# A change to a kernel

A Trainium2 kernel in Tile. Each change is traced through the code before it is run; then its result is given, and at the end why.

## The inputs

From the reference program:

~~~python
kernel_name = 'mk_prb_d1_jaxref_r8_84e0dd'
~~~

The reference program's inputs, by name, type and shape:

~~~text
L0_attn_x: float32 [4, 512, 256]
L0_attn_Wq: float32 [256, 256]
L0_attn_Wk: float32 [64, 256]
L0_attn_Wv: float32 [64, 256]
L0_attn_Wp: float32 [256, 256]
L0_ffn_gate_w: float32 [16, 256]
L0_ffn_w_gate_up: float32 [16, 256, 352]
L0_ffn_w_down: float32 [16, 176, 256]
L0_ffn_shared_gate_up: float32 [256, 704]
L0_ffn_shared_down: float32 [352, 256]
~~~

## The kernel

This version passes the check below.

~~~python
from contextlib import ExitStack
import numpy as np
import concourse.bass as bass
import concourse.tile as tile
from concourse import mybir
from concourse._compat import with_exitstack
from concourse.masks import make_identity, make_upper_triangular
F32 = mybir.dt.float32
I32 = mybir.dt.int32
U32 = mybir.dt.uint32
AF = mybir.ActivationFunctionType
ALU = mybir.AluOpType
AX = mybir.AxisListType
P = 128
B, T, H = 4, 512, 256
NT = T // P
NTT = B * NT
NH = H // P
G, C, D = 4, 4, 16
SLOT = 32
HEADS = G * C + G
NQK = HEADS * D
NV = G * D
E, TOPK, I = 16, 2, 176
IH = I // 2
SI = 2 * I
SK = -(-SI // P)
NPROJ = NQK + NV + E
NB = (B * T * TOPK - E) // P + E
EPS = 1e-5
MASKED = -1e30
@with_exitstack
def tile_attn_moe_block(
    ctx: ExitStack, tc: tile.TileContext, x, w_in, w_p, w_gu, w_d, w_sg, w_su, w_sd, cos, sin, out
):
    nc = tc.nc
    const = ctx.enter_context(tc.tile_pool(name="const", bufs=1))
    sb = ctx.enter_context(tc.tile_pool(name="sb", bufs=2))
    dram = ctx.enter_context(tc.tile_pool(name="dram", bufs=1, space=bass.MemoryType.DRAM))
    psum = ctx.enter_context(tc.tile_pool(name="psum", bufs=7, space=bass.MemoryType.PSUM))
    psum_a = ctx.enter_context(tc.tile_pool(name="psum_a", bufs=1, space=bass.MemoryType.PSUM))
    def bank(name):
        return psum.tile([P, T], F32, tag="bank", name=name)
    xn = []
    for b in range(B):
        t = const.tile([P, NT, H], F32, name=f"xn_{b}")
        nc.sync.dma_start(out=t, in_=x[b].rearrange("(t p) h -> p t h", p=P))
        xn.append(t)
        if b == 0:
            w_in_sb = const.tile([P, NH, NPROJ], F32, name="w_in_sb")
            nc.scalar.dma_start(out=w_in_sb, in_=w_in.rearrange("(c p) n -> p c n", p=P))
    cos_sb = const.tile([P, NT, D], F32, name="cos_sb")
    nc.scalar.dma_start(out=cos_sb, in_=cos.rearrange("(t p) d -> p t d", p=P))
    sin_sb = const.tile([P, NT, D], F32, name="sin_sb")
    nc.scalar.dma_start(out=sin_sb, in_=sin.rearrange("(t p) d -> p t d", p=P))
    zeros = const.tile([P, H], F32, name="zeros")
    nc.vector.memset(zeros, 0.0)
    x_d = dram.tile([NB * P, H], F32, name="x_d")
    y_d = dram.tile([NB * P, H], F32, name="y_d")
    nc.sync.dma_start(
        out=x_d.rearrange("(p k) h -> p k h", p=P),
        in_=zeros.unsqueeze(1).to_broadcast([P, NB, H]),
    )
    w_sg_sb = const.tile([P, NH, SI], F32, name="w_sg_sb")
    nc.sync.dma_start(out=w_sg_sb, in_=w_sg.rearrange("(c p) n -> p c n", p=P))
    w_su_sb = const.tile([P, NH, SI], F32, name="w_su_sb")
    nc.sync.dma_start(out=w_su_sb, in_=w_su.rearrange("(c p) n -> p c n", p=P))
    w_sd_sb = const.tile([P, SK, H], F32, name="w_sd_sb")
    for k in range(SK):
        m = min(P, SI - k * P)
        nc.sync.dma_start(out=w_sd_sb[:m, k, :], in_=w_sd[k * P : k * P + m, :])
    w_p_sb = const.tile([P, NH, H], F32, name="w_p_sb")
    nc.sync.dma_start(out=w_p_sb, in_=w_p.rearrange("c p n -> p c n"))
    w_gu_sb = const.tile([P, NH, E * SI], F32, name="w_gu_sb")
    for c in range(NH):
        nc.sync.dma_start(out=w_gu_sb[:, c, :], in_=w_gu[c * P : (c + 1) * P, :])
    ident = const.tile([P, P], F32, name="ident")
    make_identity(nc, ident)
    before = const.tile([P, P], F32, name="before")
    make_upper_triangular(nc, before, val=1.0, diag=False)
    ones = const.tile([P, P], F32, name="ones")
    nc.gpsimd.memset(ones, 1.0)
    mask = const.tile([P, T], F32, name="mask")
    nc.gpsimd.memset(mask, 0.0)
    nc.gpsimd.affine_select(
        out=mask[:, T - P :],
        in_=mask[:, T - P :],
        compare_op=ALU.is_ge,
        fill=MASKED,
        base=0,
        pattern=[[-1, P]],
        channel_multiplier=1,
    )
    minus_half = const.tile([P, NT], F32, name="minus_half")
    nc.gpsimd.memset(minus_half, -0.5)
    def counted(name, shape, pattern):
        whole = const.tile([P, *shape], I32, name=f"{name}_i")
        nc.gpsimd.iota(whole, pattern=pattern, base=0, channel_multiplier=0)
        t = const.tile([P, *shape], F32, name=name)
        nc.gpsimd.tensor_copy(t, whole)
        return t
    places = counted("places", [E], [[1, E]])
    filled = counted("filled", [E], [[P, E]])
    blocks = counted("blocks", [NB], [[1, NB]])
    earlier = const.tile([P, E, E], F32, name="earlier")
    nc.gpsimd.memset(earlier, 1.0)
    nc.gpsimd.affine_select(
        out=earlier,
        in_=earlier,
        compare_op=ALU.is_gt,
        fill=0.0,
        base=0,
        pattern=[[1, E], [-1, E]],
        channel_multiplier=0,
    )
    qk_pad, v_pad = [], []
    for n in range(3):
        t = const.tile([P, HEADS, SLOT], F32, name=f"qk_pad_{n}")
        nc.gpsimd.memset(t, 0.0)
        nc.gpsimd.memset(t[:, C * G :, D : D + 1], 1.0)
        qk_pad.append(t)
    for n in range(2):
        t = const.tile([P, NT, G, SLOT], F32, name=f"v_pad_{n}")
        nc.gpsimd.memset(t, 0.0)
        nc.gpsimd.memset(t[:, :, :, D : D + 1], 0.5)
        v_pad.append(t)
    xnT = const.tile([P, NH, B * T], F32, name="xnT")
    picks = const.tile([P, TOPK, NTT, E], F32, name="picks")
    share = const.tile([P, TOPK, NTT], F32, name="share")
    rank = psum_a.tile([P, T], F32, tag="av", name="rank")
    def route(b):
        xt = xn[b]
        mv = sb.tile([P, NT, 2], F32, tag="mv", name=f"mv_{b}")
        for t in range(NT):
            st = sb.tile([P, 6], F32, tag="st", name=f"st_{b}_{t}")
            nc.vector.bn_stats(st, xt[:, t, :])
            nc.vector.bn_aggr(mv[:, t, :], st)
        rstd = sb.tile([P, NT], F32, tag="rstd", name=f"rstd_{b}")
        nc.vector.tensor_scalar(rstd, mv[:, :, 1], EPS, None, ALU.add)
        nc.gpsimd.tensor_tensor(rstd, rstd, minus_half, ALU.pow)
        for t in range(NT):
            nc.vector.tensor_scalar(
                xt[:, t, :], xt[:, t, :], mv[:, t, 0:1], rstd[:, t : t + 1], ALU.subtract, ALU.mult
            )
        for c in range(NH):
            tp = bank(f"xnT_ps_{b}_{c}")
            for t in range(NT):
                nc.tensor.transpose(tp[:, t * P : (t + 1) * P], xt[:, t, c * P : (c + 1) * P], ident)
            nc.scalar.copy(xnT[:, c, b * T : (b + 1) * T], tp)
        lg = bank(f"lg_{b}")[:, : NT * E].rearrange("p (t e) -> p t e", e=E)
        for t in range(NT):
            for c in range(NH):
                nc.tensor.matmul(
                    lg[:, t, :],
                    xnT[:, c, b * T + t * P : b * T + (t + 1) * P],
                    w_in_sb[:, c, NQK + NV :],
                    start=(c == 0),
                    stop=(c == NH - 1),
                )
        top = sb.tile([P, NT], F32, tag="top", name=f"top_{b}")
        nc.vector.tensor_reduce(top, lg, AX.X, ALU.max)
        sc = sb.tile([P, NT, E], F32, tag="sc", name=f"sc_{b}")
        nc.vector.tensor_tensor(sc, lg, top.unsqueeze(2).to_broadcast([P, NT, E]), ALU.subtract)
        nc.scalar.activation(sc, sc, AF.Exp)
        den = sb.tile([P, NT], F32, tag="den", name=f"den_{b}")
        nc.vector.tensor_reduce(den, sc, AX.X, ALU.add)
        nc.vector.reciprocal(den, den)
        nc.vector.tensor_tensor(sc, sc, den.unsqueeze(2).to_broadcast([P, NT, E]), ALU.mult)
        best = sb.tile([P, NT, 8], F32, tag="best", name=f"best_{b}")
        place = sb.tile([P, NT, 8], U32, tag="place", name=f"place_{b}")
        for t in range(NT):
            nc.vector.max(best[:, t, :], sc[:, t, :])
            nc.vector.max_index(place[:, t, :], best[:, t, :], sc[:, t, :])
        placed = sb.tile([P, NT, TOPK], F32, tag="placed", name=f"placed_{b}")
        nc.vector.tensor_copy(placed, place[:, :, :TOPK])
        tiles = slice(b * NT, (b + 1) * NT)
        for k in range(TOPK):
            nc.vector.tensor_tensor(
                picks[:, k, tiles, :],
                placed[:, :, k : k + 1].to_broadcast([P, NT, E]),
                places.unsqueeze(1).to_broadcast([P, NT, E]),
                ALU.is_equal,
            )
            nc.vector.tensor_scalar(share[:, k, tiles], best[:, :, k], 0.5, None, ALU.mult)
        both = sb.tile([P, NT, E], F32, tag="both", name=f"both_{b}")
        nc.vector.tensor_tensor(both, picks[:, 0, tiles, :], picks[:, 1, tiles, :], ALU.add)
        nc.tensor.matmul(
            rank[:, b * NT * E : (b + 1) * NT * E],
            before,
            both.rearrange("p t e -> p (t e)"),
            start=(b == 0),
            stop=False,
            skip_group_check=True,
        )
        for t in range(NT):
            n = NTT - (b * NT + t)
            nc.tensor.matmul(
                rank[:, (NTT + 1 - n) * E : (NTT + 1) * E].rearrange("p (n e) -> p n e", e=E),
                ones,
                both[:, t : t + 1, :].to_broadcast([P, n, E]),
                start=False,
                stop=(b == B - 1 and t == NT - 1),
                skip_group_check=True,
            )
    slot = const.tile([P, TOPK, NTT], I32, name="slot")
    owner = const.tile([P, NB], I32, name="owner")
    def dispatch():
        held = sb.tile([P, E, E], F32, tag="held", bufs=1, name="held_0")
        nc.vector.tensor_tensor(
            held,
            rank[:, NTT * E : (NTT + 1) * E].unsqueeze(2).to_broadcast([P, E, E]),
            filled.unsqueeze(1).to_broadcast([P, E, E]),
            ALU.is_gt,
        )
        n_of = sb.tile([P, E], F32, tag="n_of", bufs=1, name="n_of")
        nc.vector.tensor_reduce(n_of, held, AX.X, ALU.add)
        held = sb.tile([P, E, E], F32, tag="held", bufs=1, name="held_1")
        nc.vector.tensor_tensor(
            held, n_of.unsqueeze(1).to_broadcast([P, E, E]), earlier, ALU.mult
        )
        first = sb.tile([P, E], F32, tag="first", bufs=1, name="first")
        nc.vector.tensor_reduce(first, held, AX.X, ALU.add)
        row = sb.tile([P, NTT, E], F32, tag="row", bufs=1, name="row")
        nc.vector.scalar_tensor_tensor(
            out=row,
            in0=first.unsqueeze(1).to_broadcast([P, NTT, E]),
            scalar=float(P),
            in1=rank[:, : NTT * E].rearrange("p (t e) -> p t e", e=E),
            op0=ALU.mult,
            op1=ALU.add,
        )
        own = sb.tile([P, TOPK, NTT, E], F32, tag="b2k", bufs=2, name="own")
        nc.vector.tensor_tensor(
            own.rearrange("p k t e -> p k (t e)"),
            row.rearrange("p t e -> p (t e)").unsqueeze(1).to_broadcast([P, TOPK, NTT * E]),
            picks.rearrange("p k t e -> p k (t e)"),
            ALU.mult,
        )
        slot_f = sb.tile([P, TOPK, NTT], F32, tag="slot_f", bufs=1, name="slot_f")
        nc.vector.tensor_reduce(slot_f, own, AX.X, ALU.add)
        nc.vector.tensor_copy(slot, slot_f)
        for t in range(NTT):
            for k in range(TOPK):
                put = nc.gpsimd.indirect_dma_start(
                    out=x_d,
                    out_offset=bass.IndirectOffsetOnAxis(ap=slot[:, k, t : t + 1], axis=0),
                    in_=xn[t // NT][:, t % NT, :],
                    in_offset=None,
                )
                tc.declare_no_dep(put.ins, group="scatter", reason="all rows are different")
                tc.add_to_no_dep_group("scatter", put.ins)
        last = sb.tile([P, E], F32, tag="last", bufs=1, name="last")
        nc.vector.tensor_tensor(last, first, n_of, ALU.add)
        past = sb.tile([P, NB, E], F32, tag="past", bufs=1, name="past")
        nc.vector.tensor_tensor(
            past,
            last.unsqueeze(1).to_broadcast([P, NB, E]),
            blocks.unsqueeze(2).to_broadcast([P, NB, E]),
            ALU.is_le,
        )
        owner_f = sb.tile([P, NB], F32, tag="owner_f", bufs=1, name="owner_f")
        nc.vector.tensor_reduce(owner_f, past, AX.X, ALU.add)
        nc.vector.tensor_scalar(owner_f, owner_f, float(E - 1), None, ALU.min)
        nc.vector.tensor_copy(owner, owner_f)
    def batch(b):
        return dict(
            b=b, kT=sb.tile([P, T], F32, tag="kT", name=f"kT_{b}"), v=v_pad[b % 2], qk={}, qT={}
        )
    def q_turned(s, i, nm):
        qk = s["qk"][i]
        tq = bank(f"{nm}_ps_{s['b']}_{i}")
        for c in range(C):
            nc.tensor.transpose(
                tq[:, c * P : (c + 1) * P],
                qk[:, c * G : (c + 1) * G, :].rearrange("p g s -> p (g s)"),
                ident,
            )
        qT = sb.tile([P, C, P], F32, tag="qT", bufs=3, name=f"{nm}_{s['b']}_{i}")
        nc.scalar.copy(qT, tq.rearrange("p (c q) -> p c q", c=C))
        s["qT"][i] = qT
    def project(s, t):
        b = s["b"]
        half = D // 2
        pj = bank(f"proj_{b}_{t}")
        for c in range(NH):
            nc.tensor.matmul(
                pj[:, : NQK + NV],
                xnT[:, c, b * T + t * P : b * T + (t + 1) * P],
                w_in_sb[:, c, : NQK + NV],
                start=(c == 0),
                stop=(c == NH - 1),
            )
        heads = pj[:, :NQK].rearrange("p (h d) -> p h d", d=D)
        straight = sb.tile([P, HEADS, D], F32, tag="straight", name=f"straight_{b}_{t}")
        nc.vector.tensor_tensor(
            straight, heads, cos_sb[:, t : t + 1, :].to_broadcast([P, HEADS, D]), ALU.mult
        )
        crossed = sb.tile([P, HEADS, D], F32, tag="crossed", name=f"crossed_{b}_{t}")
        for h in range(2):
            nc.vector.tensor_tensor(
                crossed[:, :, h * half : (h + 1) * half],
                heads[:, :, (1 - h) * half : (2 - h) * half],
                sin_sb[:, t : t + 1, h * half : (h + 1) * half].to_broadcast([P, HEADS, half]),
                ALU.mult,
            )
        nc.scalar.copy(
            s["v"][:, t, :, :D], pj[:, NQK : NQK + NV].rearrange("p (g d) -> p g d", d=D)
        )
        qk = qk_pad[(b * NT + t) % len(qk_pad)]
        nc.vector.tensor_tensor(qk[:, :, :D], straight, crossed, ALU.add)
        s["qk"][t] = qk
        q_turned(s, t, "qT")
        tk = bank(f"kT_ps_{b}_{t}")
        nc.tensor.transpose(tk[:, :P], qk[:, C * G :, :].rearrange("p g s -> p (g s)"), ident)
        nc.scalar.copy(s["kT"][:, t * P : (t + 1) * P], tk[:, :P])
    def maxima(s, i, c):
        b, w = s["b"], (i + 1) * P
        scs = []
        for g in range(G):
            rows = slice(g * SLOT, g * SLOT + D)
            scs.append(bank(f"sc_{b}_{i}_{c}_{g}"))
            nc.tensor.matmul(
                scs[-1][:, :w], s["qT"][i][rows, c, :], s["kT"][rows, :w], start=True, stop=True
            )
        for g in range(G):
            junk = sb.tile([P, T], F32, tag="junk", bufs=1, name=f"junk_{b}_{i}_{c}_{g}")
            nc.vector.tensor_tensor_reduce(
                out=junk[:, :w],
                in0=scs[g][:, :w],
                in1=mask[:, T - w :],
                scale=-1.0,
                scalar=3e38,
                op0=ALU.add,
                op1=ALU.min,
                accum_out=s["qk"][i][:, c * G + g, D : D + 1],
            )
    def weights(s, i, j):
        b = s["b"]
        pr = sb.tile([P, G, T], F32, tag="pr", bufs=3, name=f"pr_{b}_{i}_{j}")
        sts = []
        for g in range(G):
            rows = slice(g * SLOT, g * SLOT + D + 1)
            sts.append(bank(f"st_{b}_{i}_{j}_{g}"))
            nc.tensor.matmul(
                sts[-1],
                s["kT"][rows, j * P : (j + 1) * P],
                s["qT"][i][rows, :, :].rearrange("p c q -> p (c q)"),
                start=True,
                stop=True,
            )
        for g in range(G):
            nc.scalar.activation(pr[:, g, :], sts[g], AF.Exp, scale=1.0 / D**0.5)
        if j == i:
            nc.gpsimd.affine_select(
                out=pr,
                in_=pr,
                compare_op=ALU.is_ge,
                fill=0.0,
                base=0,
                pattern=[[0, G * C], [1, P]],
                channel_multiplier=-1,
            )
        return pr
    def values(s, i, j, pr, start, stop):
        if start:
            s["av"] = psum_a.tile([P, T], F32, tag="av", name=f"av_{s['b']}_{i}")
        for g in range(G):
            nc.tensor.matmul(
                s["av"][g * SLOT : (g + 1) * SLOT, :],
                s["v"][:, j, g, :],
                pr[:, g, :],
                start=start,
                stop=stop,
            )
    def normalise(s, i):
        b = s["b"]
        avs = sb.tile([P, T], F32, tag="b2k", bufs=2, name=f"avs_{b}_{i}")
        nc.scalar.copy(avs, s["av"])
        tp = bank(f"avT_{b}_{i}")
        for c in range(C):
            nc.tensor.transpose(tp[:, c * P : (c + 1) * P], avs[:, c * P : (c + 1) * P], ident)
        sums = tp.rearrange("p (h s) -> p h s", s=SLOT)
        den = sb.tile([P, C * G], F32, tag="pden", name=f"pden_{b}_{i}")
        nc.vector.reciprocal(den, sums[:, :, D])
        attn = sb.tile([P, C * G, D], F32, tag="attn", name=f"attn_{b}_{i}")
        nc.vector.tensor_tensor(
            attn, sums[:, :, :D], den.unsqueeze(2).to_broadcast([P, C * G, D]), ALU.mult
        )
        ta = bank(f"attnT_ps_{b}_{i}")
        flat = attn.rearrange("p h d -> p (h d)")
        for k in range(NH):
            nc.tensor.transpose(ta[:, k * P : (k + 1) * P], flat[:, k * P : (k + 1) * P], ident)
        attnT = sb.tile([P, NH, P], F32, tag="attnT", name=f"attnT_{b}_{i}")
        nc.scalar.copy(attnT.rearrange("p k t -> p (k t)"), ta[:, :H])
        s["attnT"] = attnT
    shared = {}
    def shared_up(b, k):
        m = min(P, SI - k * P)
        if k == 0:
            shared[b] = sb.tile([P, SK, T], F32, tag="hs", bufs=3, name=f"hs_{b}")
        ps = []
        for nm, w in (("g", w_sg_sb), ("u", w_su_sb)):
            ps.append(bank(f"s{nm}_{b}_{k}"))
            for c in range(NH):
                nc.tensor.matmul(
                    ps[-1][:m],
                    w[:, c, k * P : k * P + m],
                    xnT[:, c, b * T : (b + 1) * T],
                    start=(c == 0),
                    stop=(c == NH - 1),
                )
        hs = shared[b][:m, k, :]
        nc.scalar.activation(hs, ps[0][:m], AF.Tanh, scale=0.5)
        nc.vector.scalar_tensor_tensor(
            out=hs, in0=hs, scalar=1.0, in1=ps[0][:m], op0=ALU.add, op1=ALU.mult
        )
        nc.vector.tensor_tensor(hs, hs, ps[1][:m], ALU.mult)
    def collect(s, t):
        b = s["b"]
        o = bank(f"o_{b}_{t}")
        tok = slice(t * P, (t + 1) * P)
        for k in range(SK):
            m = min(P, SI - k * P)
            nc.tensor.matmul(
                o[:, :H], shared[b][:m, k, tok], w_sd_sb[:m, k, :], start=(k == 0), stop=False
            )
        for k in range(NH):
            nc.tensor.matmul(
                o[:, :H], s["attnT"][:, k, :], w_p_sb[:, k, :], start=False, stop=(k == NH - 1)
            )
        xr = sb.tile([P, H], F32, tag="row1", bufs=8, name=f"xr_{b}_{t}")
        nc.sync.dma_start(out=xr, in_=x[b, tok, :])
        nc.vector.scalar_tensor_tensor(
            out=xn[b][:, t, :], in0=o[:, :H], scalar=0.5, in1=xr, op0=ALU.mult, op1=ALU.add
        )
    def rows_in(k):
        xs = sb.tile([P, H], F32, tag="row1", bufs=8, name=f"xs_{k}")
        nc.sync.dma_start(out=xs, in_=x_d[k * P : (k + 1) * P, :])
        wd = sb.tile([IH, 2, H], F32, tag="wd", bufs=3, name=f"wd_{k}")
        e = nc.sync.value_load(owner[0:1, k : k + 1], min_val=0, max_val=E - 1)
        nc.sync.dma_start(out=wd, in_=w_d[bass.ds(e, 1)].rearrange("o p c n -> (o p) c n"))
        tp = bank(f"xsT_ps_{k}")
        for c in range(NH):
            nc.tensor.transpose(tp[:, c * P : (c + 1) * P], xs[:, c * P : (c + 1) * P], ident)
        xsT = sb.tile([P, NH, P], F32, tag="xsT", name=f"xsT_{k}")
        nc.scalar.copy(xsT.rearrange("p c t -> p (c t)"), tp[:, :H])
        return dict(k=k, xsT=xsT, wd=wd)
    def up(m):
        k = m["k"]
        e = nc.tensor.value_load(owner[0:1, k : k + 1], min_val=0, max_val=E - 1)
        gu = bank(f"gu_{k}")
        for c in range(NH):
            nc.tensor.matmul(
                gu[:, :SI],
                m["xsT"][:, c, :],
                w_gu_sb[:, c, bass.ds(e * SI, SI)],
                start=(c == 0),
                stop=(c == NH - 1),
            )
        h = sb.tile([P, I], F32, tag="h", name=f"h_{k}")
        nc.scalar.activation(h, gu[:, :I], AF.Tanh, scale=0.5)
        nc.vector.scalar_tensor_tensor(
            out=h, in0=h, scalar=1.0, in1=gu[:, :I], op0=ALU.add, op1=ALU.mult
        )
        nc.vector.tensor_tensor(h, h, gu[:, I:SI], ALU.mult)
        m["h"] = h
    def turn(m):
        k = m["k"]
        tp = bank(f"hT_ps_{k}")
        for c in range(2):
            nc.tensor.transpose(tp[:IH, c * P : (c + 1) * P], m["h"][:, c * IH : (c + 1) * IH], ident)
        hT = sb.tile([IH, 2, P], F32, tag="hT", name=f"hT_{k}")
        nc.vector.tensor_copy(hT.rearrange("p c t -> p (c t)"), tp[:IH, : 2 * P])
        m["hT"] = hT
    def down(m):
        k = m["k"]
        y = bank(f"y_{k}")
        for c in range(2):
            nc.tensor.matmul(
                y[:, :H], m["hT"][:, c, :], m["wd"][:, c, :], start=(c == 0), stop=(c == 1)
            )
        ys = sb.tile([P, H], F32, tag="ys", bufs=3, name=f"ys_{k}")
        nc.scalar.copy(ys, y[:, :H])
        nc.scalar.dma_start(out=y_d[k * P : (k + 1) * P, :], in_=ys)
    def combine(t):
        b, i = t // NT, t % NT
        got = []
        for k in range(TOPK):
            yt = sb.tile([P, H], F32, tag="row1", bufs=8, name=f"yt_{t}_{k}")
            nc.gpsimd.indirect_dma_start(
                out=yt,
                out_offset=None,
                in_=y_d,
                in_offset=bass.IndirectOffsetOnAxis(ap=slot[:, k, t : t + 1], axis=0),
            )
            got.append(yt)
        o = sb.tile([P, H], F32, tag="ys", bufs=3, name=f"o_sb_{t}")
        nc.vector.scalar_tensor_tensor(
            out=o, in0=got[0], scalar=share[:, 0, t : t + 1], in1=xn[b][:, i, :], op0=ALU.mult, op1=ALU.add
        )
        nc.vector.scalar_tensor_tensor(
            out=o, in0=got[1], scalar=share[:, 1, t : t + 1], in1=o, op0=ALU.mult, op1=ALU.add
        )
        nc.sync.dma_start(out=out[b, i * P : (i + 1) * P, :], in_=o)
    def attention(b):
        s = batch(b)
        for i in range(NT):
            project(s, i)
            yield 2
            for c in range(C):
                maxima(s, i, c)
                yield 1
            q_turned(s, i, "qmT")
            tiles = [i, *range(i)]
            prs = {}
            done = 0
            for n, j in enumerate(tiles):
                prs[j] = weights(s, i, j)
                if n >= 2:
                    values(s, i, tiles[n - 1], prs[tiles[n - 1]], n == 2, False)
                    done += 1
                yield 2
            if i > 0:
                values(s, i, tiles[-1], prs[tiles[-1]], i == 1, False)
            values(s, i, i, prs[i], i == 0, True)
            yield 2
            normalise(s, i)
            collect(s, i)
            yield 3
    def experts():
        live = {}
        for k in range(NB + 3):
            if k < NB:
                live[k] = rows_in(k)
            if 0 <= k - 1 < NB:
                up(live[k - 1])
            if 0 <= k - 2 < NB:
                turn(live[k - 2])
            if 0 <= k - 3 < NB:
                down(live.pop(k - 3))
            yield 1
            if k % 8 == 7 and k // 8 < SK:
                shared_up(B - 1, k // 8)
                yield 1
    def shared_ups(b):
        for k in range(SK):
            shared_up(b, k)
            yield 1
    def chain(*streams):
        for stream in streams:
            yield from stream
    def together(a, a_total, d, d_total):
        done_a = done_d = 0
        for weight in a:
            done_a += weight
            while done_d * a_total < done_a * d_total:
                step = next(d, None)
                if step is None:
                    break
                done_d += step
        for _ in d:
            pass
    per_batch = sum(2 + C + 2 * (i + 1) + 2 + 3 for i in range(NT))
    for b in range(B):
        route(b)
    dispatch()
    together(attention(0), per_batch, chain(shared_ups(0), shared_ups(1), shared_ups(2)), 3 * SK + 6)
    together(
        chain(attention(1), attention(2), attention(3)),
        3 * per_batch,
        experts(),
        int((NB + 3 + SK) * 1.1),
    )
    for t in range(NTT):
        combine(t)
def _rotation():
    half = D // 2
    inv = (np.float32(1.0) / np.float32(10000.0) ** (np.arange(half, dtype=np.float32) / np.float32(half)))
    ang = np.arange(T, dtype=np.float32)[:, None] * inv.astype(np.float32)[None, :]
    c, s = np.cos(ang), np.sin(ang)
    return np.concatenate([c, c], 1).astype(np.float32), np.concatenate([-s, s], 1).astype(np.float32)
def kernel(**inputs):
    import concourse.bacc as bacc
    from concourse.bass_utils import run_bass_kernel_spmd
    a = {k.removeprefix("L0_"): np.asarray(v) for k, v in inputs.items()}
    wq = a["attn_Wq"].reshape(G, C, D, H).transpose(3, 1, 0, 2).reshape(H, G * C * D)
    w_in = np.concatenate([wq, a["attn_Wk"].T, a["attn_Wv"].T, a["ffn_gate_w"].T], axis=1)
    w_p = a["attn_Wp"].reshape(H, G, C, D).transpose(2, 1, 3, 0).reshape(NH, P, H)
    cos, sin = _rotation()
    arrays = {
        "x": a["attn_x"],
        "w_in": w_in,
        "w_p": w_p,
        "w_gu": a["ffn_w_gate_up"].transpose(1, 0, 2).reshape(H, E * SI),
        "w_d": a["ffn_w_down"].reshape(E, 2, IH, H).transpose(0, 2, 1, 3),
        "w_sg": a["ffn_shared_gate_up"][:, :SI],
        "w_su": a["ffn_shared_gate_up"][:, SI:],
        "w_sd": a["ffn_shared_down"],
        "cos": cos,
        "sin": sin,
    }
    arrays = {f"in_{k}": np.ascontiguousarray(v) for k, v in arrays.items()}
    nc = bacc.Bacc("TRN2", target_bir_lowering=False, num_devices=1)
    args = [
        nc.dram_tensor(k, v.shape, mybir.dt.from_np(v.dtype), kind="ExternalInput").ap()
        for k, v in arrays.items()
    ]
    out = nc.dram_tensor("out", (B, T, H), F32, kind="ExternalOutput").ap()
    with tile.TileContext(nc) as tc:
        tile_attn_moe_block(tc, *args, out)
    r = run_bass_kernel_spmd(nc, [arrays], core_ids=[0])
    return r.results[0]["out"]
~~~

## The check

Each version is built for the chip and then run in the instruction-level simulator with its race detector on. The run must end, and the outputs must be finite and agree with the reference within bounds. A version can fail by a data race, a semaphore race, a deadlock, NaN or inf, wrong values, a read of memory that it has not written, or a refusal by the build. The simulator fills memory that was never written with NaN and refuses most reads of bytes that still belong to an earlier tile. Tile gives a tile its slot at its first write; tiles of one tag take their slots in the order in which the code first writes them, while other ready work may be reordered; a deadlock over slots is found when the kernel is built.

## Change 1, to the kernel above

~~~diff
--- before.py
+++ after.py
@@ -26,6 +26,7 @@
 SI = 2 * I
 SK = -(-SI // P)
 NPROJ = NQK + NV + E
+ROW = H + 2
 NB = (B * T * TOPK - E) // P + E
 EPS = 1e-5
 MASKED = -1e30
@@ -43,8 +44,8 @@
         return psum.tile([P, T], F32, tag="bank", name=name)
     xn = []
     for b in range(B):
-        t = const.tile([P, NT, H], F32, name=f"xn_{b}")
-        nc.sync.dma_start(out=t, in_=x[b].rearrange("(t p) h -> p t h", p=P))
+        t = const.tile([P, NT, ROW], F32, name=f"xn_{b}")
+        nc.sync.dma_start(out=t[:, :, :H], in_=x[b].rearrange("(t p) h -> p t h", p=P))
         xn.append(t)
         if b == 0:
             w_in_sb = const.tile([P, NH, NPROJ], F32, name="w_in_sb")
@@ -53,14 +54,22 @@
     nc.scalar.dma_start(out=cos_sb, in_=cos.rearrange("(t p) d -> p t d", p=P))
     sin_sb = const.tile([P, NT, D], F32, name="sin_sb")
     nc.scalar.dma_start(out=sin_sb, in_=sin.rearrange("(t p) d -> p t d", p=P))
-    zeros = const.tile([P, H], F32, name="zeros")
-    nc.vector.memset(zeros, 0.0)
-    x_d = dram.tile([NB * P, H], F32, name="x_d")
-    y_d = dram.tile([NB * P, H], F32, name="y_d")
+    unused = const.tile([P, ROW], F32, name="unused")
+    nc.vector.memset(unused, 0.0)
+    nc.gpsimd.iota(
+        unused[:, H : H + 1].bitcast(I32),
+        pattern=[[0, 1]],
+        base=TOPK * NTT * P,
+        channel_multiplier=1,
+    )
+    x_d = dram.tile([NB * P, ROW], F32, name="x_d")
+    y_d = dram.tile([(TOPK * NTT + 1) * P, H], F32, name="y_d")
     nc.sync.dma_start(
-        out=x_d.rearrange("(p k) h -> p k h", p=P),
-        in_=zeros.unsqueeze(1).to_broadcast([P, NB, H]),
+        out=x_d.rearrange("(k p) h -> p k h", p=P),
+        in_=unused.unsqueeze(1).to_broadcast([P, NB, ROW]),
     )
+    goal = const.tile([P, TOPK, NTT], I32, name="goal")
+    nc.gpsimd.iota(goal, pattern=[[P, TOPK * NTT]], base=0, channel_multiplier=1)
     w_sg_sb = const.tile([P, NH, SI], F32, name="w_sg_sb")
     nc.sync.dma_start(out=w_sg_sb, in_=w_sg.rearrange("(c p) n -> p c n", p=P))
     w_su_sb = const.tile([P, NH, SI], F32, name="w_su_sb")
@@ -91,6 +100,17 @@
         pattern=[[-1, P]],
         channel_multiplier=1,
     )
+    ceiling = const.tile([P, P], F32, name="ceiling")
+    nc.gpsimd.memset(ceiling, 3e38)
+    nc.gpsimd.affine_select(
+        out=ceiling,
+        in_=ceiling,
+        compare_op=ALU.is_ge,
+        fill=0.0,
+        base=0,
+        pattern=[[1, P]],
+        channel_multiplier=-1,
+    )
     minus_half = const.tile([P, NT], F32, name="minus_half")
     nc.gpsimd.memset(minus_half, -0.5)
     def counted(name, shape, pattern):
@@ -114,7 +134,7 @@
         channel_multiplier=0,
     )
     qk_pad, v_pad = [], []
-    for n in range(3):
+    for n in range(2):
         t = const.tile([P, HEADS, SLOT], F32, name=f"qk_pad_{n}")
         nc.gpsimd.memset(t, 0.0)
         nc.gpsimd.memset(t[:, C * G :, D : D + 1], 1.0)
@@ -133,14 +153,22 @@
         mv = sb.tile([P, NT, 2], F32, tag="mv", name=f"mv_{b}")
         for t in range(NT):
             st = sb.tile([P, 6], F32, tag="st", name=f"st_{b}_{t}")
-            nc.vector.bn_stats(st, xt[:, t, :])
+            nc.vector.bn_stats(st, xt[:, t, :H])
             nc.vector.bn_aggr(mv[:, t, :], st)
         rstd = sb.tile([P, NT], F32, tag="rstd", name=f"rstd_{b}")
         nc.vector.tensor_scalar(rstd, mv[:, :, 1], EPS, None, ALU.add)
         nc.gpsimd.tensor_tensor(rstd, rstd, minus_half, ALU.pow)
+        shift = sb.tile([P, NT], F32, tag="shift", name=f"shift_{b}")
+        nc.vector.scalar_tensor_tensor(
+            out=shift, in0=mv[:, :, 0], scalar=-1.0, in1=rstd, op0=ALU.mult, op1=ALU.mult
+        )
         for t in range(NT):
-            nc.vector.tensor_scalar(
-                xt[:, t, :], xt[:, t, :], mv[:, t, 0:1], rstd[:, t : t + 1], ALU.subtract, ALU.mult
+            nc.scalar.activation(
+                xt[:, t, :H],
+                xt[:, t, :H],
+                AF.Identity,
+                bias=shift[:, t : t + 1],
+                scale=rstd[:, t : t + 1],
             )
         for c in range(NH):
             tp = bank(f"xnT_ps_{b}_{c}")
@@ -205,7 +233,8 @@
     slot = const.tile([P, TOPK, NTT], I32, name="slot")
     owner = const.tile([P, NB], I32, name="owner")
     def dispatch():
-        held = sb.tile([P, E, E], F32, tag="held", bufs=1, name="held_0")
+        room = sb.tile([P, G * T], F32, tag="pr", bufs=3, name="room")
+        held = room[:, : E * E].rearrange("p (a e) -> p a e", e=E)
         nc.vector.tensor_tensor(
             held,
             rank[:, NTT * E : (NTT + 1) * E].unsqueeze(2).to_broadcast([P, E, E]),
@@ -214,13 +243,13 @@
         )
         n_of = sb.tile([P, E], F32, tag="n_of", bufs=1, name="n_of")
         nc.vector.tensor_reduce(n_of, held, AX.X, ALU.add)
-        held = sb.tile([P, E, E], F32, tag="held", bufs=1, name="held_1")
+        held = room[:, E * E : 2 * E * E].rearrange("p (a e) -> p a e", e=E)
         nc.vector.tensor_tensor(
             held, n_of.unsqueeze(1).to_broadcast([P, E, E]), earlier, ALU.mult
         )
         first = sb.tile([P, E], F32, tag="first", bufs=1, name="first")
         nc.vector.tensor_reduce(first, held, AX.X, ALU.add)
-        row = sb.tile([P, NTT, E], F32, tag="row", bufs=1, name="row")
+        row = room[:, 2 * E * E : 3 * E * E].rearrange("p (t e) -> p t e", e=E)
         nc.vector.scalar_tensor_tensor(
             out=row,
             in0=first.unsqueeze(1).to_broadcast([P, NTT, E]),
@@ -239,19 +268,24 @@
         slot_f = sb.tile([P, TOPK, NTT], F32, tag="slot_f", bufs=1, name="slot_f")
         nc.vector.tensor_reduce(slot_f, own, AX.X, ALU.add)
         nc.vector.tensor_copy(slot, slot_f)
-        for t in range(NTT):
-            for k in range(TOPK):
+        for b, k in ((0, 0), (1, 0), (0, 1), (1, 1), (2, 0), (3, 0), (2, 1), (3, 1)):
+            tiles = slice(b * NT, (b + 1) * NT)
+            nc.vector.tensor_copy(xn[b][:, :, H].bitcast(I32), goal[:, k, tiles])
+            nc.vector.tensor_copy(xn[b][:, :, H + 1], share[:, k, tiles])
+            for t in range(NT):
                 put = nc.gpsimd.indirect_dma_start(
                     out=x_d,
-                    out_offset=bass.IndirectOffsetOnAxis(ap=slot[:, k, t : t + 1], axis=0),
-                    in_=xn[t // NT][:, t % NT, :],
+                    out_offset=bass.IndirectOffsetOnAxis(
+                        ap=slot[:, k, b * NT + t : b * NT + t + 1], axis=0
+                    ),
+                    in_=xn[b][:, t, :],
                     in_offset=None,
                 )
                 tc.declare_no_dep(put.ins, group="scatter", reason="all rows are different")
                 tc.add_to_no_dep_group("scatter", put.ins)
         last = sb.tile([P, E], F32, tag="last", bufs=1, name="last")
         nc.vector.tensor_tensor(last, first, n_of, ALU.add)
-        past = sb.tile([P, NB, E], F32, tag="past", bufs=1, name="past")
+        past = room[:, 3 * E * E : 3 * E * E + NB * E].rearrange("p (n e) -> p n e", e=E)
         nc.vector.tensor_tensor(
             past,
             last.unsqueeze(1).to_broadcast([P, NB, E]),
@@ -264,7 +298,7 @@
         nc.vector.tensor_copy(owner, owner_f)
     def batch(b):
         return dict(
-            b=b, kT=sb.tile([P, T], F32, tag="kT", name=f"kT_{b}"), v=v_pad[b % 2], qk={}, qT={}
+            b=b, kT=sb.tile([P, T], F32, tag="kT", name=f"kT_{b}"), v=v_pad[b % 2], qk={}, qT={}, attnT={}
         )
     def q_turned(s, i, nm):
         qk = s["qk"][i]
@@ -275,7 +309,7 @@
                 qk[:, c * G : (c + 1) * G, :].rearrange("p g s -> p (g s)"),
                 ident,
             )
-        qT = sb.tile([P, C, P], F32, tag="qT", bufs=3, name=f"{nm}_{s['b']}_{i}")
+        qT = sb.tile([P, C, P], F32, tag="qT", bufs=4, name=f"{nm}_{s['b']}_{i}")
         nc.scalar.copy(qT, tq.rearrange("p (c q) -> p c q", c=C))
         s["qT"][i] = qT
     def project(s, t):
@@ -291,11 +325,11 @@
                 stop=(c == NH - 1),
             )
         heads = pj[:, :NQK].rearrange("p (h d) -> p h d", d=D)
-        straight = sb.tile([P, HEADS, D], F32, tag="straight", name=f"straight_{b}_{t}")
+        straight = sb.tile([P, HEADS, D], F32, tag="straight", bufs=1, name=f"straight_{b}_{t}")
         nc.vector.tensor_tensor(
             straight, heads, cos_sb[:, t : t + 1, :].to_broadcast([P, HEADS, D]), ALU.mult
         )
-        crossed = sb.tile([P, HEADS, D], F32, tag="crossed", name=f"crossed_{b}_{t}")
+        crossed = sb.tile([P, HEADS, D], F32, tag="crossed", bufs=1, name=f"crossed_{b}_{t}")
         for h in range(2):
             nc.vector.tensor_tensor(
                 crossed[:, :, h * half : (h + 1) * half],
@@ -309,6 +343,8 @@
         qk = qk_pad[(b * NT + t) % len(qk_pad)]
         nc.vector.tensor_tensor(qk[:, :, :D], straight, crossed, ALU.add)
         s["qk"][t] = qk
+    def turned(s, t):
+        b, qk = s["b"], s["qk"][t]
         q_turned(s, t, "qT")
         tk = bank(f"kT_ps_{b}_{t}")
         nc.tensor.transpose(tk[:, :P], qk[:, C * G :, :].rearrange("p g s -> p (g s)"), ident)
@@ -350,7 +386,15 @@
             )
         for g in range(G):
             nc.scalar.activation(pr[:, g, :], sts[g], AF.Exp, scale=1.0 / D**0.5)
-        if j == i:
+        if j == i and b == 0:
+            for g in range(G):
+                nc.vector.tensor_tensor(
+                    pr[:, g, :].rearrange("p (c q) -> p c q", c=C),
+                    pr[:, g, :].rearrange("p (c q) -> p c q", c=C),
+                    ceiling.unsqueeze(1).to_broadcast([P, C, P]),
+                    ALU.min,
+                )
+        elif j == i:
             nc.gpsimd.affine_select(
                 out=pr,
                 in_=pr,
@@ -386,35 +430,44 @@
         nc.vector.tensor_tensor(
             attn, sums[:, :, :D], den.unsqueeze(2).to_broadcast([P, C * G, D]), ALU.mult
         )
+        s["attn"] = attn
+    def across(s, i):
+        b, attn = s["b"], s["attn"]
         ta = bank(f"attnT_ps_{b}_{i}")
         flat = attn.rearrange("p h d -> p (h d)")
         for k in range(NH):
             nc.tensor.transpose(ta[:, k * P : (k + 1) * P], flat[:, k * P : (k + 1) * P], ident)
-        attnT = sb.tile([P, NH, P], F32, tag="attnT", name=f"attnT_{b}_{i}")
+        attnT = sb.tile([P, NH, P], F32, tag="attnT", bufs=4, name=f"attnT_{b}_{i}")
         nc.scalar.copy(attnT.rearrange("p k t -> p (k t)"), ta[:, :H])
-        s["attnT"] = attnT
+        s["attnT"][i] = attnT
     shared = {}
-    def shared_up(b, k):
+    def shared_gate(b, k):
         m = min(P, SI - k * P)
         if k == 0:
             shared[b] = sb.tile([P, SK, T], F32, tag="hs", bufs=3, name=f"hs_{b}")
-        ps = []
-        for nm, w in (("g", w_sg_sb), ("u", w_su_sb)):
-            ps.append(bank(f"s{nm}_{b}_{k}"))
-            for c in range(NH):
-                nc.tensor.matmul(
-                    ps[-1][:m],
-                    w[:, c, k * P : k * P + m],
-                    xnT[:, c, b * T : (b + 1) * T],
-                    start=(c == 0),
-                    stop=(c == NH - 1),
-                )
+        ps = shared_half(b, k, "g", w_sg_sb)
         hs = shared[b][:m, k, :]
-        nc.scalar.activation(hs, ps[0][:m], AF.Tanh, scale=0.5)
+        nc.scalar.activation(hs, ps[:m], AF.Tanh, scale=0.5)
         nc.vector.scalar_tensor_tensor(
-            out=hs, in0=hs, scalar=1.0, in1=ps[0][:m], op0=ALU.add, op1=ALU.mult
-        )
-        nc.vector.tensor_tensor(hs, hs, ps[1][:m], ALU.mult)
+            out=hs, in0=hs, scalar=1.0, in1=ps[:m], op0=ALU.add, op1=ALU.mult
+        )
+    def shared_up(b, k):
+        m = min(P, SI - k * P)
+        ps = shared_half(b, k, "u", w_su_sb)
+        hs = shared[b][:m, k, :]
+        nc.vector.tensor_tensor(hs, hs, ps[:m], ALU.mult)
+    def shared_half(b, k, nm, w):
+        m = min(P, SI - k * P)
+        ps = bank(f"s{nm}_{b}_{k}")
+        for c in range(NH):
+            nc.tensor.matmul(
+                ps[:m],
+                w[:, c, k * P : k * P + m],
+                xnT[:, c, b * T : (b + 1) * T],
+                start=(c == 0),
+                stop=(c == NH - 1),
+            )
+        return ps
     def collect(s, t):
         b = s["b"]
         o = bank(f"o_{b}_{t}")
@@ -426,25 +479,28 @@
             )
         for k in range(NH):
             nc.tensor.matmul(
-                o[:, :H], s["attnT"][:, k, :], w_p_sb[:, k, :], start=False, stop=(k == NH - 1)
-            )
-        xr = sb.tile([P, H], F32, tag="row1", bufs=8, name=f"xr_{b}_{t}")
+                o[:, :H], s["attnT"][t][:, k, :], w_p_sb[:, k, :], start=False, stop=(k == NH - 1)
+            )
+        xr = sb.tile([P, H], F32, tag="xr", bufs=2, name=f"xr_{b}_{t}")
         nc.sync.dma_start(out=xr, in_=x[b, tok, :])
         nc.vector.scalar_tensor_tensor(
-            out=xn[b][:, t, :], in0=o[:, :H], scalar=0.5, in1=xr, op0=ALU.mult, op1=ALU.add
+            out=xn[b][:, t, :H], in0=o[:, :H], scalar=0.5, in1=xr, op0=ALU.mult, op1=ALU.add
         )
     def rows_in(k):
-        xs = sb.tile([P, H], F32, tag="row1", bufs=8, name=f"xs_{k}")
+        xs = sb.tile([P, ROW], F32, tag="xs", bufs=6, name=f"xs_{k}")
         nc.sync.dma_start(out=xs, in_=x_d[k * P : (k + 1) * P, :])
         wd = sb.tile([IH, 2, H], F32, tag="wd", bufs=3, name=f"wd_{k}")
         e = nc.sync.value_load(owner[0:1, k : k + 1], min_val=0, max_val=E - 1)
         nc.sync.dma_start(out=wd, in_=w_d[bass.ds(e, 1)].rearrange("o p c n -> (o p) c n"))
+        return dict(k=k, xs=xs, wd=wd)
+    def rows_turned(m):
+        k, xs = m["k"], m["xs"]
         tp = bank(f"xsT_ps_{k}")
         for c in range(NH):
             nc.tensor.transpose(tp[:, c * P : (c + 1) * P], xs[:, c * P : (c + 1) * P], ident)
         xsT = sb.tile([P, NH, P], F32, tag="xsT", name=f"xsT_{k}")
         nc.scalar.copy(xsT.rearrange("p c t -> p (c t)"), tp[:, :H])
-        return dict(k=k, xsT=xsT, wd=wd)
+        m["xsT"] = xsT
     def up(m):
         k = m["k"]
         e = nc.tensor.value_load(owner[0:1, k : k + 1], min_val=0, max_val=E - 1)
@@ -470,7 +526,7 @@
         for c in range(2):
             nc.tensor.transpose(tp[:IH, c * P : (c + 1) * P], m["h"][:, c * IH : (c + 1) * IH], ident)
         hT = sb.tile([IH, 2, P], F32, tag="hT", name=f"hT_{k}")
-        nc.vector.tensor_copy(hT.rearrange("p c t -> p (c t)"), tp[:IH, : 2 * P])
+        nc.scalar.copy(hT.rearrange("p c t -> p (c t)"), tp[:IH, : 2 * P])
         m["hT"] = hT
     def down(m):
         k = m["k"]
@@ -479,100 +535,115 @@
             nc.tensor.matmul(
                 y[:, :H], m["hT"][:, c, :], m["wd"][:, c, :], start=(c == 0), stop=(c == 1)
             )
-        ys = sb.tile([P, H], F32, tag="ys", bufs=3, name=f"ys_{k}")
-        nc.scalar.copy(ys, y[:, :H])
-        nc.scalar.dma_start(out=y_d[k * P : (k + 1) * P, :], in_=ys)
+        ys = sb.tile([P, H], F32, tag="ys", bufs=4, name=f"ys_{k}")
+        nc.scalar.activation(ys, y[:, :H], AF.Copy, scale=m["xs"][:, H + 1 : H + 2])
+        put = nc.gpsimd.indirect_dma_start(
+            out=y_d,
+            out_offset=bass.IndirectOffsetOnAxis(ap=m["xs"][:, H : H + 1].bitcast(I32), axis=0),
+            in_=ys,
+            in_offset=None,
+        )
+        tc.declare_no_dep(put.ins, group="results", reason="all rows are different")
+        tc.add_to_no_dep_group("results", put.ins)
     def combine(t):
         b, i = t // NT, t % NT
-        got = []
-        for k in range(TOPK):
-            yt = sb.tile([P, H], F32, tag="row1", bufs=8, name=f"yt_{t}_{k}")
-            nc.gpsimd.indirect_dma_start(
-                out=yt,
-                out_offset=None,
-                in_=y_d,
-                in_offset=bass.IndirectOffsetOnAxis(ap=slot[:, k, t : t + 1], axis=0),
-            )
-            got.append(yt)
-        o = sb.tile([P, H], F32, tag="ys", bufs=3, name=f"o_sb_{t}")
-        nc.vector.scalar_tensor_tensor(
-            out=o, in0=got[0], scalar=share[:, 0, t : t + 1], in1=xn[b][:, i, :], op0=ALU.mult, op1=ALU.add
-        )
-        nc.vector.scalar_tensor_tensor(
-            out=o, in0=got[1], scalar=share[:, 1, t : t + 1], in1=o, op0=ALU.mult, op1=ALU.add
-        )
+        yt = sb.tile([P, TOPK, H], F32, tag="yt", bufs=2, name=f"yt_{t}")
+        nc.sync.dma_start(
+            out=yt,
+            in_=y_d[: TOPK * NTT * P].rearrange("(k t p) h -> t p k h", k=TOPK, p=P)[t],
+        )
+        o = sb.tile([P, H], F32, tag="ys", bufs=4, name=f"o_sb_{t}")
+        nc.vector.tensor_tensor(o, yt[:, 0, :], yt[:, 1, :], ALU.add)
+        nc.vector.tensor_tensor(o, o, xn[b][:, i, :H], ALU.add)
         nc.sync.dma_start(out=out[b, i * P : (i + 1) * P, :], in_=o)
-    def attention(b):
-        s = batch(b)
-        for i in range(NT):
-            project(s, i)
-            yield 2
-            for c in range(C):
-                maxima(s, i, c)
-                yield 1
-            q_turned(s, i, "qmT")
-            tiles = [i, *range(i)]
-            prs = {}
-            done = 0
-            for n, j in enumerate(tiles):
-                prs[j] = weights(s, i, j)
-                if n >= 2:
-                    values(s, i, tiles[n - 1], prs[tiles[n - 1]], n == 2, False)
-                    done += 1
-                yield 2
-            if i > 0:
-                values(s, i, tiles[-1], prs[tiles[-1]], i == 1, False)
-            values(s, i, i, prs[i], i == 0, True)
-            yield 2
-            normalise(s, i)
-            collect(s, i)
-            yield 3
-    def experts():
-        live = {}
-        for k in range(NB + 3):
-            if k < NB:
-                live[k] = rows_in(k)
-            if 0 <= k - 1 < NB:
-                up(live[k - 1])
-            if 0 <= k - 2 < NB:
-                turn(live[k - 2])
-            if 0 <= k - 3 < NB:
-                down(live.pop(k - 3))
-            yield 1
-            if k % 8 == 7 and k // 8 < SK:
-                shared_up(B - 1, k // 8)
-                yield 1
-    def shared_ups(b):
-        for k in range(SK):
-            shared_up(b, k)
-            yield 1
-    def chain(*streams):
-        for stream in streams:
-            yield from stream
-    def together(a, a_total, d, d_total):
-        done_a = done_d = 0
-        for weight in a:
-            done_a += weight
-            while done_d * a_total < done_a * d_total:
-                step = next(d, None)
-                if step is None:
-                    break
-                done_d += step
-        for _ in d:
-            pass
-    per_batch = sum(2 + C + 2 * (i + 1) + 2 + 3 for i in range(NT))
     for b in range(B):
         route(b)
     dispatch()
-    together(attention(0), per_batch, chain(shared_ups(0), shared_ups(1), shared_ups(2)), 3 * SK + 6)
-    together(
-        chain(attention(1), attention(2), attention(3)),
-        3 * per_batch,
-        experts(),
-        int((NB + 3 + SK) * 1.1),
-    )
-    for t in range(NTT):
-        combine(t)
+    N_SLOTS = NTT * C
+    AFTER = 14
+    late = 12
+    early, mid, end = {}, {}, {}
+    def at(when, slot, what, *args):
+        when.setdefault(slot, []).append((what, args))
+    state = [batch(0)]
+    def of(n):
+        while len(state) <= n // NT:
+            state.append(batch(len(state)))
+        return state[n // NT]
+    def do_project(n):
+        project(of(n), n % NT)
+    def do_turned(n):
+        turned(of(n), n % NT)
+    def do_qm(n):
+        q_turned(of(n), n % NT, "qmT")
+    prs = {}
+    def do_weights(n, j):
+        prs[n, j] = weights(of(n), n % NT, j)
+    def do_values(n, j, start, stop):
+        values(of(n), n % NT, j, prs.pop((n, j)), start, stop)
+    def do_normalise(n):
+        normalise(of(n), n % NT)
+    def do_across(n):
+        across(of(n), n % NT)
+    def do_collect(n):
+        collect(of(n), n % NT)
+    for n in range(NTT):
+        i = n % NT
+        first = n * C
+        if n > 0:
+            at(mid, first - 3, do_project, n)
+            at(mid, first - 1, do_turned, n)
+        at(early, first + C, do_qm, n)
+        for q, j in enumerate([i, *range(i)]):
+            at(end, first + C + 1 + q, do_weights, n, j)
+            if q > 0:
+                at(mid, first + C + 2 + q, do_values, n, j, q == 1, False)
+        summed = first + C + 3 + i
+        at(mid, summed, do_values, n, i, i == 0, True)
+        at(mid, summed + 1, do_normalise, n)
+        at(mid, summed + 2, do_across, n)
+        at(mid, max(summed + 3, late + n), do_collect, n)
+    blocks_of = {}
+    for k in range(NB):
+        blocks_of[late + k] = k
+    shares = [(b, k) for b in range(3) for k in range(SK)]
+    shared_of = {2 + n: w for n, w in enumerate(shares)}
+    shared_of |= {24 + 4 * k: (3, k) for k in range(SK)}
+    live = {}
+    with tc.manual_schedule(
+        engines={mybir.EngineType.PE, mybir.EngineType.DVE, mybir.EngineType.Activation}
+    ):
+        do_project(0)
+        do_turned(0)
+        for n in range(N_SLOTS + AFTER):
+            k = blocks_of.get(n)
+            ahead = blocks_of.get(n + 2)
+            if ahead is not None:
+                live[ahead] = rows_in(ahead)
+            if k is not None:
+                up(live[k])
+            if n in shared_of:
+                shared_gate(*shared_of[n])
+            if n < N_SLOTS:
+                maxima(of(n // C), n // C % NT, n % C)
+            for what, args in early.get(n, ()):
+                what(*args)
+            if k is not None and k - 1 in live:
+                down(live.pop(k - 1))
+            elif k is None and blocks_of.get(n - 1) is not None:
+                down(live.pop(blocks_of[n - 1]))
+            if n + 1 in blocks_of:
+                rows_turned(live[blocks_of[n + 1]])
+            for what, args in mid.get(n, ()):
+                what(*args)
+            for what, args in end.get(n, ()):
+                what(*args)
+            if n in shared_of:
+                shared_up(*shared_of[n])
+            if k is not None:
+                turn(live[k])
+        for t in range(NTT):
+            combine(t)
 def _rotation():
     half = D // 2
     inv = (np.float32(1.0) / np.float32(10000.0) ** (np.arange(half, dtype=np.float32) / np.float32(half)))
~~~

### Trace

1. Hunks, in diff order.
- `ROW = 258`; `xn` becomes [P,4,258], loaded into `:H`.
- `unused` replaces `zeros`; `x_d` is widened; `y_d` has 33·128 rows; `goal` is an iota.
- `ceiling` is a new constant; `qk_pad` goes from 3 to 2.
- `route`: normalisation moves to ScalarE with `shift`.
- `dispatch`: scratch is cut from `room` (tag `pr`); columns H and H+1 of `xn` are filled before each scatter.
- `qT` bufs 4, `straight`/`crossed` bufs 1, `turned` split off.
- `weights`: batch 0 masks by `min` with `ceiling`.
- `across` split off, `attnT` bufs 4; the shared expert is split into gate and up; tag `hs` keeps `bufs=3`.
- Tag `row1` becomes `xr` (2), `xs` (6), `yt` (2); `ys` bufs 4; `down` scales and scatters; `combine` loads plainly.
- A slot timetable runs under `tc.manual_schedule` for PE, DVE and ACT.

2. SBUF space, in bytes per partition, each tile rounded up to 32.
Const: xn 16512, w_in 3200, cos/sin 512, unused 1056, goal 128, w_sg/w_su 5632, w_sd 3072, w_p 2048, w_gu 45056, ident/before/ones 1536, mask 2048, ceiling 512, minus_half 32, counted tiles 640 (NB = 47), earlier 1024, qk_pad 5120, v_pad 4096, xnT 16384, picks 2048, share/slot/owner 448. Sum 111104.
Pool `sb`: pr 24576, b2k 4096, kT 4096, qT 8192, straight/crossed 2560, junk 2048, attn 2048, attnT 4096, hs 18432, xr 2048, xs 6336, wd 6144, xsT 2048, h 1408, hT 2048, ys 4096, yt 4096, small tags 2624. Sum 100992.
The total is 212096, against 212000 for the passing version by the same count. The Trainium skill, "SBUF — State Buffer", gives about 208 KiB usable, 212992. It fits by 896 bytes; the figure is approximate, so a small risk stays.

3. New columns and indices. `nc.vector.tensor_copy(xn[b][:, :, H].bitcast(I32), goal[:, k, tiles])` and the `share` copy write columns 256 and 257 before the scatter reads `xn[b][:, t, :]`. `goal[p,k,t] = (16k+t)·128+p`, which matches `"(k t p) h -> t p k h"` in `combine`. The k=1 copy overwrites bytes that the k=0 scatter reads; `declare_no_dep` covers only the scatters among themselves, so this dependency is still tracked. `room` is used up to column 768+752 = 1520 of 2048. In range.

4. Padding rows. With `"(k p) h -> p k h"`, row k·128+p of `x_d` carries index 4096+p. Indices are therefore unique inside one scatter and stay below 4224. Different blocks write the same rows 4096+p with no ordering, in group `results`. `combine` never reads those rows, but the race detector could object at run time. Left open.

5. `qk_pad` with two tiles. `project(n)` runs in slot 4n−3, and `do_qm(n−2)` last reads that pad in slot 4n−4. For n=2 these are slots 5 and 4. `maxima(n)` writes column D in slots 4n..4n+3 and `do_qm(n)` follows in 4n+4. The order holds. `v_pad[b%2]` is last read in slot 16b+22 and rewritten in 16b+29. `kT` is last read in 16b+20, and `kT_{b+2}` is first written in 16b+31.

6. `av`, one bank. The group starts in slot 4n+7 and `normalise` runs in 4n+8+i. For n=3, `normalise` is in slot 23, and tile 4 starts in slot 23. `mid[23]` lists tile 3 first because the `for n` loop appended it first, so the bank is freed in time.

7. `pr`, `qT`, `attnT`. For n=3 the diagonal `pr` lives from slot 17 to 22, and the others are written in 18, 19, 20 and each read one slot later. The diagonal of tile 4 arrives in 21. At most two are live. `qT_n` lives 4n−1..4n+3 and `qmT_n` 4n+4..4n+8, within four slots. `attnT_0` lives 9..12 and `attnT_1` 14..15. No shortage.

8. `wd`, three slots. `wd_k` is loaded in slot k+10 and read by `down(k)` in slot k+13, where `rows_in(k+3)` stands earlier in the code. That load is on the sync queue, outside the manual engines, and `down(k)` needs nothing issued after it there. It stalls and resumes. `xs` has at most four tiles live of six.

9. `hs`, three slots. `shared_of` maps slots 2–4 to batch 0, 5–7 to batch 1, 8–10 to batch 2, and `{24 + 4 * k: (3, k)}` puts batch 3 in slots 24, 28, 32. `hs_0`, `hs_1` and `hs_2` fill the tag by slot 8. Is one free in slot 24? `hs_0` is last read by `collect(3)`: first = 12, summed = 12+4+3+3 = 22, `normalise` 23, `across` 24, `collect` in max(25, 15) = 25. `hs_1` is last read in slot 41 and `hs_2` in slot 57. The first write of `hs_3`, `nc.scalar.activation(hs, ps[:m], AF.Tanh, scale=0.5)` in slot 24, therefore waits for PE matmuls of slot 25.

10. Does that wait close a cycle? The body of `manual_schedule` is not printed; the call names PE, DVE and ACT as the engines whose order the timetable sets. The Trainium skill, "PSUM — Partial Sum Buffer", states that ScalarE's queue is strict FIFO and that matmuls start and complete in program order. In code order:
- ACT, slot 24: the Tanh into `hs_3` waits for a slot.
- ACT, later in slot 24: `rows_turned(live[13])` has `nc.scalar.copy(xsT…)`, queued behind it.
- PE, start of slot 25: `up(live[13])` reads `xsT_13`.
- PE, `mid` of slot 25: the matmuls of `collect(3)` on `shared[0]` stand behind `up(13)`.
So Tanh waits on `collect(3)`, which waits on `up(13)`, which waits on the `xsT_13` copy, which waits on Tanh. The ScalarE `hT_12` copy from `turn` in slot 24, read by `down(12)` in slot 25, closes a second loop. The removed code issued `shared_up(B - 1, …)` inside `experts()`, after all of `attention(0)`; that ordering went with it.

11. Remaining places. `ceiling[p,q]` keeps 3e38 where q−p ≥ 0 and 0 elsewhere, the same mask as the GpSimd select, and `min` with 0 zeroes a positive weight. `collect` for batch 3 starts at tile 12 in slot 58, after slot 32. The last `collect`, tile 15, is in slot 73, inside the 78 trips. `down(46)` runs in slot 59 by the `elif`. Whether `AF.Copy` accepts a per-partition `scale` at build time, the Trainium skill does not say; the operand is an fp32 SBUF column written through `x_d`.

12. Forecast. The cycle of steps 9 and 10 follows from fixed slot numbers and does not depend on data or timing once the three engines keep code order. A deadlock over slots is found when the kernel is built, so it comes before the possible race on rows 4096+p. The only rivals at build time are the narrow space margin and an operand refusal, both possible rather than certain. The version is expected to deadlock on tag `hs` in slot 24.

Verdict before the run: it deadlocks (chance of passing: 10 in 100).

### Result

The version deadlocked.

~~~text
DeadlockException: Deadlock detected!
Tile xr_1_1_2807 (needed by I-2808, InstDMACopy from kernel.py::485) is waiting for a slot of tag 'xr' of pool 'sb' (bufs=2); all of that tag's slots are held by xr_0_3_2280, xr_1_0_2381.
Tile xs_17_2402 (needed by I-2403, InstDMACopy from kernel.py::491) is waiting for a slot of tag 'xs' of pool 'sb' (bufs=6); all of that tag's slots are held by xs_11_1873, xs_12_1964, xs_13_2031, xs_14_2120, xs_15_2216, xs_16_2317.
Tile hs_3_2149 (needed by I-2153, InstActivation from kernel.py::450) is waiting for a slot of tag 'hs' of pool 'sb' (bufs=3); all of that tag's slots are held by hs_0_656, hs_1_749, hs_2_867.
Tile xsT_ps_13_2186 (needed by I-2187, InstMatmult from kernel.py::500) is waiting for a slot of tag 'bank' of pool 'psum' (bufs=7); all of that tag's slots are held by qmT_ps_1_1_2171, sc_1_2_0_0_2155, sc_1_2_0_1_2157, sc_1_2_0_2_2159, sc_1_2_0_3_2161, sg_3_0_2150, y_11_2178.
Tile wd_15_2218 (needed by I-2228, InstDMACopy from kernel.py::494) is waiting for a slot of tag 'wd' of pool 'sb' (bufs=3); all of that tag's slots are held by wd_12_1966, wd_13_2033, wd_14_2122.
If the tiles on a line above must be live at the same time, raise bufs= for their tag or give some of them another tag.
  line 680, in kernel: with tile.TileContext(nc) as tc:
~~~

## Trying a fix

Steps 9 and 10 hold: `hs_3_2149`, needed by I-2153, waits while `hs_0_656`, `hs_1_749` and `hs_2_867` hold all three slots. Batch 3 must start after slot 25; a fourth `hs` buffer costs 6144 bytes where 896 remain. The `xr`, `xs`, `xsT_ps_13` and `wd` lines likely follow.

~~~diff
--- before.py
+++ after.py
@@ -609,5 +609,5 @@
     shares = [(b, k) for b in range(3) for k in range(SK)]
     shared_of = {2 + n: w for n, w in enumerate(shares)}
-    shared_of |= {24 + 4 * k: (3, k) for k in range(SK)}
+    shared_of |= {28 + 4 * k: (3, k) for k in range(SK)}
     live = {}
     with tc.manual_schedule(
~~~

Batch 3 now uses slots 28, 32 and 36. `collect(3)` releases `hs_0` in slot 25, earlier in code order on every manual engine, so the Tanh no longer waits for later work. The first reader of `hs_3`, `collect(12)`, stands in slot 58. No bytes or buffers are added. The tight space total and the unordered writes to rows 4096+p, which the deadlock may have hidden, remain the main risks; a pass is more likely than not. Chance of passing: 77 in 100.

The patched version failed with a data race.

~~~text
RaceCondition: Single-core race (core 0)
WRITE(y_d_87) without proper synchronization with prior op WRITE(y_d_87) that updates DMASW1_49 to 80, but this WRITE only waited on DMASW1_49 >= 64. Both are SDMA packets (numbered per (queue, engine) ring, over the whole run, in the order their producers registered them): prior is packet #33 on SWDGE queue 0 (qPoolDynamic) engine 15; current is packet #36 on SWDGE queue 0 (qPoolDynamic) engine 15: same ring (engine 15), but no packet from #33 up to (not including) #36 carries DMB or WB, and a bit on the later packet itself orders nothing before it. Remedy: DMB or WB on the earlier packet (or [cut]
[cut]
~~~

### A second try, on top of the first

The deadlock on `hs` is gone; a race that it hid now shows, the one that step 4 left open. The cut message sets a write to `y_d_87`, packet #36, against an earlier write, packet #33, on the same ring, with a wait for 64 where 80 was needed. `down` scatters by the index in column H. The new fill puts 4096+p into row k·128+p of `x_d` for every k, so padding rows of several blocks aim at one row of `y_d`, while group `results` declares all rows different. One ring does not order two writes. The repair can make that declaration true: with the index 4096+k·128+p and 32+47 blocks in `y_d`, every row has one writer, and the scatters can stay unordered.

~~~diff
--- before.py
+++ after.py
@@ -55,17 +55,23 @@
     sin_sb = const.tile([P, NT, D], F32, name="sin_sb")
     nc.scalar.dma_start(out=sin_sb, in_=sin.rearrange("(t p) d -> p t d", p=P))
-    unused = const.tile([P, ROW], F32, name="unused")
+    unused = const.tile([P, H], F32, name="unused")
     nc.vector.memset(unused, 0.0)
+    spare = sb.tile([P, NB, 2], F32, tag="junk", bufs=1, name="spare")
+    nc.vector.memset(spare, 0.0)
     nc.gpsimd.iota(
-        unused[:, H : H + 1].bitcast(I32),
-        pattern=[[0, 1]],
+        spare[:, :, 0].bitcast(I32),
+        pattern=[[P, NB]],
         base=TOPK * NTT * P,
         channel_multiplier=1,
     )
     x_d = dram.tile([NB * P, ROW], F32, name="x_d")
-    y_d = dram.tile([(TOPK * NTT + 1) * P, H], F32, name="y_d")
+    y_d = dram.tile([(TOPK * NTT + NB) * P, H], F32, name="y_d")
     nc.sync.dma_start(
-        out=x_d.rearrange("(k p) h -> p k h", p=P),
-        in_=unused.unsqueeze(1).to_broadcast([P, NB, ROW]),
+        out=x_d.rearrange("(k p) h -> p k h", p=P)[:, :, :H],
+        in_=unused.unsqueeze(1).to_broadcast([P, NB, H]),
+    )
+    nc.sync.dma_start(
+        out=x_d.rearrange("(k p) h -> p k h", p=P)[:, :, H:],
+        in_=spare,
     )
     goal = const.tile([P, TOPK, NTT], I32, name="goal")
~~~

Padding indices now run from 4096 to 10111, each once and inside `y_d`, and real rows keep their indices below 4096, so no two writes in `results` meet. `spare` takes 376 bytes of the 2048-byte `junk` slot before its first use in `maxima`, so no SBUF space is added. Remaining risks are the strided `iota` output, the second fill with 8-byte runs, and a further fault in the part not yet simulated. A pass is likely. Chance of passing: 82 in 100.

The patched version passed the check.

The pass confirms both repairs: the slot shift alone removed the deadlock, and distinct padding rows then removed the race. The patched version was not run on a chip. It cures both for the check and makes the `results` declaration true. Given up: batch 3's shared expert starts four slots later, `y_d` grows from 33 to 79 blocks, and the fill of `x_d` writes the same bytes in two DMAs instead of one. The first try's "first reader of `hs_3`, `collect(12)`" is false: `shared_gate` reads `hs` in slot 28.

## Why change 1 failed

The code and the deadlock message give the first rule: in a fixed order, a fourth tile of a three-slot tag must not be first written ahead of the last reads of all three earlier tiles when those reads wait for work queued behind that write. Before the change, `shared_up(B - 1, ...)` ran after all of `attention(0)`.

The race gives the second: writes in a no-dependency group must go to different rows, padding included, unless something else orders them. Before the change, `down` wrote each block to its own rows of `y_d`.

On a chip. The build stops while the instructions are being ordered, so no program exists and nothing reaches a chip.

The trace in hindsight. Steps 9 and 10 decided the first failure and hold. Step 10 rested on the unprinted `manual_schedule` keeping code order; its cycle through the `xsT_13` copy is sound, but the message shows PE stopping earlier, at `xsT_ps_13`, with all seven banks held; the trace did not count banks. The first try's run reached the simulator, which settles the doubts of steps 2 and 11 for the build. It also turned the possible race of step 4 into a reported one. Those rows are never read by `combine`, so the detector objected to the unordered writes and not to a wrong output. The patched version still writes padding rows, each at its own place.

To carry over. When a change fixes engine order with a slot timetable, take each tag that has more tiles than `bufs` and check that the extra tile's first write, where one of the fixed engines makes it, stands later in the code than the last read of the tile it replaces, or that this read waits for nothing queued behind that write. When scatters are declared free of dependencies and nothing else orders them, check that their rows differ across all of them, padding included, and not only inside one scatter.
